# A change to a kernel

A Trainium2 kernel in raw Bass. Each change is traced through the code before it is run; then its result is given, and at the end why.

## The inputs

From the reference program:

~~~python
kernel_name = 'mk_adj_seq_d2_adj_r2_4c0839'
_drawn_inputs = setup_inputs
def setup_inputs(seed: int=0):
    np.random.seed(seed)
    _w = jnp.asarray
    def _rec_inputs():
        import jax
        import jax.numpy as jnp
        _gk = jax.random.key(seed)
        x = -0.0005207 + 1.001 * jax.random.normal(jax.random.fold_in(_gk, 1), (8, 2048, 128), jnp.float32)
        _a = jax.random.bernoulli(jax.random.fold_in(_gk, 2), 0.000976562, (8, 2048, 2048))
        _a = jnp.logical_or(_a, jnp.swapaxes(_a, -1, -2))
        _a = jnp.logical_or(_a, jnp.eye(2048, dtype=bool))
        _af = _a.astype(jnp.float32)
        _af = _af * jax.random.uniform(jax.random.fold_in(_gk, 3), (8, 2048, 2048), jnp.float32, 0.05, 1)
        adj = _af
        return (x, adj)
    x, adj = _rec_inputs()
    def _L0_gnn_setup():
        import jax, jax.numpy as jnp
        import numpy as np
        ALPHA = 0.2
        key = jax.random.key(seed)
        ks = jax.random.split(key, 6)
        B, N, F_IN, F_OUT = (4, 2048, 128, 128)
        return {'input': jax.random.normal(ks[0], (B, N, F_IN), dtype=jnp.float32), 'adj': jax.random.uniform(ks[1], (B, N, N), dtype=jnp.float32), 'W': jax.random.normal(ks[2], (F_IN, F_OUT), dtype=jnp.float32) * (np.sqrt(2.0) / np.sqrt(F_IN)), 'a1': jax.random.normal(ks[3], (F_OUT, 1), dtype=jnp.float32) * 0.1, 'a2': jax.random.normal(ks[4], (F_OUT, 1), dtype=jnp.float32) * 0.1, 'bias': jax.random.normal(ks[5], (N, F_OUT), dtype=jnp.float32) * 0.02}
    _L0_gnn_all = _L0_gnn_setup()
    _L0_gnn_in = {k: v for k, v in _L0_gnn_all.items() if k in ('W', 'a1', 'a2', 'bias')}
    del _L0_gnn_all
    def _L1_gnn_setup():
        import jax, jax.numpy as jnp
        import numpy as np
        BN_EPS = 1e-05
        key = jax.random.key(seed)
        k1, k2, k3, k4 = jax.random.split(key, 4)
        B, N, F = (4, 2048, 128)
        x = jax.random.normal(k1, (B, N, F), dtype=jnp.float32)
        adj = jax.random.uniform(k2, (B, N, N), dtype=jnp.float32)
        W = jax.random.normal(k3, (F, F), dtype=jnp.float32) * (1.0 / np.sqrt(F))
        b = jax.random.normal(k4, (F,), dtype=jnp.float32) * 0.01
        gamma = jnp.ones((F,), dtype=jnp.float32)
        beta = jnp.zeros((F,), dtype=jnp.float32)
        return {'x': x, 'adj': adj, 'W': W, 'b': b, 'gamma': gamma, 'beta': beta}
    _L1_gnn_all = _L1_gnn_setup()
    _L1_gnn_in = {k: v for k, v in _L1_gnn_all.items() if k in ('W', 'b', 'gamma', 'beta')}
    del _L1_gnn_all
    return {'x': x, 'adj': adj, 'L0_gnn_W': _L0_gnn_in['W'], 'L0_gnn_a1': _L0_gnn_in['a1'], 'L0_gnn_a2': _L0_gnn_in['a2'], 'L0_gnn_bias': _L0_gnn_in['bias'], 'L1_gnn_W': _L1_gnn_in['W'], 'L1_gnn_b': _L1_gnn_in['b'], 'L1_gnn_gamma': _L1_gnn_in['gamma'], 'L1_gnn_beta': _L1_gnn_in['beta']}
def setup_inputs(seed=0):
    import zlib
    import numpy as np
    out = dict(_drawn_inputs(seed))
    spreads = {'L1_gnn_gamma': (1.0, 0.2), 'L1_gnn_beta': (0.0, 0.1)}
    factors = {'L0_gnn_bias': 2.853, 'L1_gnn_b': 8.0}
    for name, (base, spread) in spreads.items():
        noise = np.random.default_rng([zlib.crc32(name.encode()), seed]).standard_normal(out[name].shape)
        drawn = base * np.exp(spread * noise) if base else spread * noise
        out[name] = jnp.asarray(drawn.astype(out[name].dtype))
    for name, factor in factors.items():
        out[name] = (out[name] * factor).astype(out[name].dtype)
    return out
~~~

## The kernel

This version passes the check below. Lines that stand in the diff are not repeated here, as marked.

~~~python
from contextlib import ExitStack
import concourse.bass as bass
from concourse import mybir
F32 = mybir.dt.float32
F32R = mybir.dt.float32r
ALU = mybir.AluOpType
ACT = mybir.ActivationFunctionType
# ... lines 8 to 14 stand in the diff
        self.n, self.half, self.par = n, half, par
    def next(self):
        return Batch(self.n + 1, self.half if self.par == 0 else self.half + 1, 1 - self.par)
    def prev(self):
        return Batch(self.n - 1, self.half if self.par == 1 else self.half - 1, 1 - self.par)
def build(nc, adjT, xT, biasT, W, WT, a12, W1, b1, gamma, beta, outT):
    B, F, N = xT.shape
    NT = N // P
    CH = 512
    NC = N // CH
# ... lines 25 to 37 stand in the diff
    X_STAGE = {0: slot_of(1, 0), 1: slot_of(1, 1), **{b: NT + 1 - b for b in range(2, B)}}
    STAGED = set(X_STAGE.values())
# ... lines 40 to 70 stand in the diff
        eps = sb("eps", [P, 1])
# ... lines 72 to 84 stand in the diff
        xp_stored = [sem(f"xp_stored{c}") for c in range(NC)]
        y_stored = [sem(f"y_stored{c}") for c in range(NC)]
        out_stored = sem("out_stored")
        wa_mm, f1_mm, f_mm, f_turned = sem("wa_mm"), sem("f1_mm"), sem("f_mm"), sem("f_turned")
        h_mm, sup_mm = sem("h_mm"), sem("sup_mm")
        whole_used = sem("whole_used")
        split_used = sem("split_used")
        l1_tile, l1_chunk = sem("l1_tile"), sem("l1_chunk")
        f1_out = sem("f1_out")
        hi_done, lo_done = sem("hi_done"), sem("lo_done")
        relu_out, exp_done = sem("relu_out"), sem("exp_done")
        h_out, y_out, sqrt_done, relu_done = sem("h_out"), sem("y_out"), sem("sqrt_done"), sem("relu_done")
        wa_out, f_out, row_out = sem("wa_out"), sem("f_out"), sem("row_out")
        leaky_done, score_begun = sem("leaky_done"), sem("score_begun")
        max_done, neg_done, rz_done = sem("max_done"), sem("neg_done"), sem("rz_done")
        xp_done, sup_out, stats_done = sem("xp_done"), sem("sup_out"), sem("stats_done")
        eps_set, mv_done, bn_done, sum_done = sem("eps_set"), sem("mv_done"), sem("bn_done"), sem("sum_done")
        hz_scaled = sem("hz_scaled")
        ident_set, hz_done, xb_done = sem("ident_set"), sem("hz_done"), sem("xb_done")
        def cols(c):
            return slice(c * CH, (c + 1) * CH)
        def tile_cols(t):
            return slice(t * P, (t + 1) * P)
        def adj_value(bt, t):
            if t == 0:
                return 16 * (bt.half + 1 + bt.par)
            if t < PRE:
                return 16 * (bt.n + 1)
            return 16 * (bt.n + 1 + (t in STAGED))
        def chunk_count(bt, t, c):
            return NS * bt.n + NC * SPLIT.index(t) + c + 1
        def wait_l0(eng, bt, t):
            if t in SPLIT:
                eng.wait_ge(split_used, chunk_count(bt, t, NC - 1))
            else:
                eng.wait_ge(whole_used, len(WHOLE) * bt.n + WHOLE.index(t) + 1)
        def wait_l1(eng, bt, k):
            if k == NT - 1:
# ... lines 123 to 138 stand in the diff
            return isinstance(bt.n, int) and bt.n == B - 1
        def steps(eng, step):
            step(Batch(0, 0, 0))
            with eng.Fori(0, (B - 2) // 2) as i:
                step(Batch(2 * i + 1, i, 1))
                step(Batch(2 * i + 2, i + 1, 0))
            step(Batch(B - 1, (B - 1) // 2, 1))
        loads = [(y_dram, b, "y") for b in range(B - 1)]
        order = [x for b in range(B - 1) for x in (("y", b), ("xp", b))] + [("xp", B - 1)]
        places = list(range(PRE)) + [slot_of(1, t) for t in SIGMA]
        home = dict(zip(order, places))
        earlier = {s: 0 for s in range(SLOTS)}
        for b in range(B):
            for t in range(NT):
                earlier[slot_of(b % 2, t)] += 1
        for s in STAGED:
            earlier[s] += 1
        for b in range(2, B):
            earlier[slot_of(b % 2, 1)] += 1
        block = ctx.enter_context(nc.Block())
        @block.sync
        def _(sp):
            def load_adj(bt, t):
                s = slot_of(bt.par, t)
                sp.dma_start(slots[s][:, :], adjT[bt.n, tile_cols(t), :]).then_inc(slot_loaded[s], 16)
            def load_x(b, s):
                sp.dma_start(slots[s][:, :], xT[b]).then_inc(slot_loaded[s], 16)
# ... lines 166 to 174 stand in the diff
                    sp.dma_start(xp_dram[bt.n][:, cols(c)], region[bt.par][:, cols(c)]).then_inc(xp_stored[c], 16)
            def step(bt):
                nx = bt.next()
                if is_first(bt):
                    for k in range(NT):
                        if k + 1 >= NT:
                            continue
                        t = k + 1
                        if t > 2:
                            sp.wait_ge(relu_out, t - 1)
                        if t < B:
                            load_x(t, X_STAGE[t])
                        if t in STAGED:
                            sp.wait_ge(f_mm, NT + 1 - t + 1)
# ... lines 189 to 196 stand in the diff
                        wait_l1(sp, pv, k)
                        if t >= PRE:
                            load_adj(bt, t)
                        elif not is_last(bt):
                            if t == 1:
                                load_x(nx.n, slot_of(nx.par, 1))
                            else:
                                load_adj(nx, 0)
                        if k == 7:
# ... lines 206 to 211 stand in the diff
                    for c in range(NC):
                        sp.wait_ge(y_out, NC * pv.n + c + 1)
                        sp.dma_start(y_dram[pv.n][:, cols(c)], region[pv.par][:, cols(c)]).then_inc(y_stored[c], 16)
                store_xp(bt)
                if not is_last(bt):
                    sp.wait_ge(h_mm, NC * (nx.n + 1))
                    load_adj(nx, 1)
            sp.dma_start(wt_sb[:, :], WT).then_inc(wt_loaded, 16)
            sp.dma_start(a12_sb[:, :], a12).then_inc(a12_loaded, 16)
            load_x(0, X_STAGE[0])
            sp.dma_start(w_sb[:, :], W).then_inc(w_loaded, 16)
            load_adj(Batch(0, 0, 0), 0)
            sp.dma_start(w1_sb[:, :], W1).then_inc(w1_loaded, 16)
            sp.dma_start(b1_sb[:, :], b1.partition_broadcast(P)).then_inc(b1_loaded, 16)
            sp.dma_start(gb[:, 0:1], gamma).then_inc(gb_loaded, 16)
            sp.dma_start(gb[:, 1:2], beta).then_inc(gb_loaded, 16)
            steps(sp, step)
            for c in range(NC):
                sp.wait_ge(y_stored[c], 16 * (B - 1))
                sp.wait_ge(xp_stored[c], 16 * B)
            for n, (what, b) in enumerate(order):
                if n >= PRE:
                    wait_l1(sp, Batch(B - 1, (B - 1) // 2, 1), n - PRE)
                s = home[what, b]
                src = y_dram if what == "y" else xp_dram
                sp.dma_start(slots[s][:, :], src[b]).then_inc(slot_loaded[s], 16)
            for b in [B - 1, *range(B - 1)]:
                n = 0 if b == B - 1 else b + 1
                sp.wait_ge(sum_done, n + 1)
                sp.dma_start(outT[b], slots[home["xp", b]][:, :]).then_inc(out_stored, 16)
            sp.wait_ge(out_stored, 16 * B)
        @block.tensor
        def _(pe):
            def f_columns(b):
                pe.wait_ge(slot_loaded[X_STAGE[b]], 16)
                if b > 0:
                    pe.wait_ge(f_out, b)
                for t in range(NT):
# ... lines 250 to 262 stand in the diff
                for q in range(TC):
                    mm = pe.matmul(banks[c][:, tile_cols(q)], x[:, tile_cols(TC * c + q)], w_sb[:, :],
                                   start=True, stop=True)
                mm.then_inc(h_mm, 1)
            def wait_acc0(bt, t, c):
                if t == 0 and is_first(bt):
                    pe.wait_ge(h_out, c + 1)
# ... lines 270 to 276 stand in the diff
                    wait_acc0(bt, t, c)
                    mm = pe.matmul(acc0[c][:, :], hz[e][:, :], scores[e][:, cols(c)],
                                   start=(t == 0), stop=(t == NT - 1))
                    if t in SPLIT:
                        mm.then_inc(split_used, 1)
# ... lines 282 to 295 stand in the diff
                for q in range(TC):
                    mm = pe.matmul(acc0[c][:, tile_cols(q)], region[bt.par][:, tile_cols(TC * c + q)], w1_sb[:, :],
                                   start=True, stop=True)
                mm.then_inc(sup_mm, 1)
            def layer1(bt, k, last=False):
                t = SIGMA[k]
                if k == 0 or t % TC == 0:
                    pe.wait_ge(sup_out, NC * bt.n + t // TC + 1)
                for c in range(NC):
                    if k == 0 and not last:
                        pe.wait_ge(h_out, NC * (bt.n + 1) + c + 1)
                    elif k == 0:
                        pe.wait_ge(y_out, NC * (bt.n - 1) + c + 1)
                    mm = pe.matmul(acc1[c][:, :], region[bt.par][:, tile_cols(t)],
                                   slots[slot_of(bt.par, t)][:, cols(c)], start=(k == 0), stop=(k == NT - 1))
                    if k == NT - 1:
                        mm.then_inc(l1_chunk, 1)
                if k < NT - 1:
                    mm.then_inc(l1_tile, 1)
            def step(bt):
                nx = bt.next()
                ahead = 0
                for t in range(NT):
                    if is_first(bt):
                        if t + 1 < B:
                            f_columns(t + 1)
                    else:
                        while ahead < min(t + 2 if t >= 2 else t + 1, NT):
                            layer1(bt.prev(), ahead)
                            ahead += 1
                    if t in SPLIT and not is_first(bt):
# ... lines 327 to 337 stand in the diff
                for c in range(NC):
                    if not is_last(bt):
                        make_h(nx, slots[slot_of(nx.par, 1)], acc1, c)
                    make_support(bt, c)
            pe.wait_ge(wt_loaded, 16)
# ... lines 343 to 349 stand in the diff
            f_columns(0)
            pe.wait_ge(w_loaded, 16)
            for c in range(NC):
                pe.wait_ge(f1_out, c + 1)
                make_h(Batch(0, 0, 0), slots[X_STAGE[0]], acc0, c)
            pe.wait_ge(w1_loaded, 16)
            steps(pe, step)
            for k in range(NT):
# ... lines 358 to 393 stand in the diff
                    if not isinstance(bt.n, int) or bt.n >= 2:
# ... lines 395 to 401 stand in the diff
                for c in range(NC):
                    act.copy(region[bt.par][:, cols(c)], acc1[c][:, :]).then_inc(y_out, 1)
            def step(bt):
                nx = bt.next()
                for t in range(NT):
                    exp(bt, t)
                    if t in SPLIT and not is_first(bt):
# ... lines 409 to 416 stand in the diff
                    positive_part(nx, 0)
                if not is_first(bt):
                    y_from_psum(bt.prev())
                if not is_last(bt):
                    positive_part(nx, 1)
                    h_from_psum(nx, acc1)
            first = Batch(0, 0, 0)
            for c in range(NC):
                act.wait_ge(f1_mm, c + 1)
                act.copy(f1_all[0][:, cols(c)], acc0[c][:, :]).then_inc(f1_out, 1)
            act.wait_ge(f1_out, NC)
            positive_part(first, 0)
            positive_part(first, 1)
            h_from_psum(first, acc0)
            steps(act, step)
            y_from_psum(Batch(B - 1, (B - 1) // 2, 1))
            act.wait_ge(mv_done, 1)
            act.wait_ge(eps_set, 1)
            act.activation(bn[:, 0:1], mv[:, 1:2], ACT.Sqrt, bias=eps[:, 0:1]).then_inc(sqrt_done, 1)
            act.wait_ge(bn_done, 4)
            for b in [B - 1, *range(B - 1)]:
                if b == B - 1:
                    y = region[b % 2]
                else:
                    s = home["y", b]
                    act.wait_ge(slot_loaded[s], 16 * (earlier[s] + 1))
                    y = slots[s]
                act.activation(y[:, :], y[:, :], ACT.Relu, scale=bn[:, 2:3], bias=bn[:, 3:4]).then_inc(relu_done, 1)
        @block.vector
# ... lines 446 to 485 stand in the diff
                    dve.wait_ge(y_out, NC * bt.n + c + 1)
                    dve.bn_stats(stats[:, bt.n, c, :], region[bt.par][:, cols(c)]).then_inc(stats_done, 1)
            def make_xp(bt, c):
                dve.wait_ge(split_used, chunk_count(bt, NT - 1, c))
                dve.wait_ge(xb_done, NC * bt.n + c + 1)
                dve.tensor_tensor(region[bt.par][:, cols(c)], acc0[c][:, :], region[bt.par][:, cols(c)],
                                  ALU.add).then_inc(xp_done, 1)
            def support_from_psum(bt, c):
                dve.wait_ge(sup_mm, NC * bt.n + c + 1)
                dve.wait_ge(xp_stored[c], 16 * (bt.n + 1))
                dve.tensor_tensor(region[bt.par][:, cols(c)].rearrange("p (t f) -> p t f", f=P),
                                  acc0[c][:, :].rearrange("p (t f) -> p t f", f=P),
                                  b1_sb[:, :].unsqueeze(1).to_broadcast([P, TC, P]), ALU.add).then_inc(sup_out, 1)
# ... lines 499 to 516 stand in the diff
                if not is_first(bt):
                    y_stats(bt.prev())
# ... lines 519 to 525 stand in the diff
                if not is_last(bt):
# ... lines 527 to 538 stand in the diff
            dve.bn_aggr(mv[:, :], stats[:, :, :, :].rearrange("p b c s -> p (b c s)")).then_inc(mv_done, 1)
            dve.wait_ge(gb_loaded, 32)
            dve.wait_ge(sqrt_done, 1)
            dve.reciprocal(bn[:, 1:2], bn[:, 0:1]).then_inc(bn_done, 1)
            dve.wait_ge(bn_done, 1)
            dve.tensor_tensor(bn[:, 2:3], gb[:, 0:1], bn[:, 1:2], ALU.mult).then_inc(bn_done, 1)
            dve.wait_ge(bn_done, 2)
            dve.tensor_tensor(bn[:, 0:1], mv[:, 0:1], bn[:, 2:3], ALU.mult).then_inc(bn_done, 1)
            dve.wait_ge(bn_done, 3)
            dve.tensor_tensor(bn[:, 3:4], gb[:, 1:2], bn[:, 0:1], ALU.subtract).then_inc(bn_done, 1)
            for n, b in enumerate([B - 1, *range(B - 1)]):
                s = home["xp", b]
                y = region[b % 2] if b == B - 1 else slots[home["y", b]]
                dve.wait_ge(slot_loaded[s], 16 * (earlier[s] + 1))
                dve.wait_ge(relu_done, n + 1)
                dve.tensor_tensor(slots[s][:, :], slots[s][:, :], y[:, :], ALU.add).then_inc(sum_done, 1)
# ... lines 555 to 567 stand in the diff
                scaled.then_inc(hz_scaled, 1)
# ... lines 569 to 589 stand in the diff
            pool.affine_select(out=ident[:, :], in_=ident[:, :], compare_op=ALU.not_equal, fill=1.0,
                               base=0, pattern=[[-1, P]], channel_multiplier=1).then_inc(ident_set, 1)
            steps(pool, step)
NEG_BIG = -3.4028234663852886e38
def kernel(x, adj, L0_gnn_W, L0_gnn_a1, L0_gnn_a2, L0_gnn_bias, L1_gnn_W, L1_gnn_b, L1_gnn_gamma, L1_gnn_beta):
    import numpy as np
    import concourse.bacc as bacc
    from concourse.bass_utils import run_bass_kernel_spmd
    def lay(a):
        return np.ascontiguousarray(a)
    x, adj, W = np.asarray(x), np.asarray(adj), np.asarray(L0_gnn_W)
    arrays = {
        "adjT": lay(adj.transpose(0, 2, 1)),
        "xT": lay(x.transpose(0, 2, 1)),
        "biasT": lay(np.asarray(L0_gnn_bias).T),
        "W": lay(W),
        "WT": lay(W.T),
        "a12": lay(np.concatenate([np.asarray(L0_gnn_a1), np.asarray(L0_gnn_a2)], axis=1)),
        "W1": lay(L1_gnn_W),
        "b1": lay(L1_gnn_b),
        "gamma": lay(np.asarray(L1_gnn_gamma).reshape(-1, 1)),
        "beta": lay(np.asarray(L1_gnn_beta).reshape(-1, 1)),
    }
    nc = bacc.Bacc("TRN2", target_bir_lowering=False, num_devices=1, dynamic_dma_scratch_size=SCRATCH)
    args = [nc.dram_tensor(name, a.shape, F32, kind="ExternalInput").ap() for name, a in arrays.items()]
    out = nc.dram_tensor("outT", arrays["xT"].shape, F32, kind="ExternalOutput").ap()
    build(nc, *args, out)
    r = run_bass_kernel_spmd(nc, [arrays], core_ids=[0])
    return np.ascontiguousarray(np.asarray(r.results[0]["outT"]).transpose(0, 2, 1))
~~~

## The check

Each version is built for the chip and then run in the instruction-level simulator with its race detector on. The run must end, and the outputs must be finite and agree with the reference within bounds. A version can fail by a data race, a semaphore race, a deadlock, NaN or inf, wrong values, a read of memory that it has not written, or a refusal by the build. The simulator fills memory that was never written with NaN and refuses most reads of bytes that still belong to an earlier tile.

## Change 1, to the kernel above

~~~diff
--- before.py
+++ after.py
@@ -8,7 +8,7 @@
 ALPHA = 0.2
 BN_EPS = 1e-5
 P = 128
-FA1, FA2, FB2 = range(3)
+FA1, FA2, FB2 = 2, 0, 1
 SCRATCH = 1024
 class Batch:
     def __init__(self, n, half, par):
@@ -25,13 +25,12 @@
     TC = CH // P
     PRE = 2
     SLOTS = NT + PRE
-    ER = 3
-    SR = 4
-    SPLIT = [1, 2, 4, 5, 7, 8, 10, 11, 13, 15]
+    ER = 4
+    SPLIT = [1, 3, 5, 7, 9, 11, 13, 15]
     WHOLE = [t for t in range(NT) if t not in SPLIT]
     NS = NC * len(SPLIT)
     SIGMA = list(range(PRE, NT - 2)) + [1, NT - 2, NT - 1, 0]
-    assert NT % ER == 1 and NS % ER == 1 and NT - 1 in SPLIT and 0 in WHOLE
+    assert NT % ER == 0 and len(SPLIT) % 2 == 0 and NT - 1 in SPLIT and 0 in WHOLE
     assert F == P and B == 8 and NT == 16 and sorted(SIGMA) == list(range(NT))
     def slot_of(par, t):
         return NT + t if (par and t < PRE) else t
@@ -40,31 +39,32 @@
     with ExitStack() as ctx:
         def sb(name, shape, dt=F32):
             return ctx.enter_context(nc.sbuf_tensor(name, shape, dt))
+        def sb_two_types(name, name_r, shape):
+            place = -(-nc.sbuf_base // 32) * 32
+            tensor = sb(name, shape)
+            return tensor, nc.alloc_sbuf_tensor_at(name_r, shape, F32R, offset=place)
         def sem(name):
             return ctx.enter_context(nc.semaphore(name))
         f1_rows = nc.dram_tensor("f1_rows", [B, N], F32, kind="Internal").ap()
         xp_dram = nc.dram_tensor("xp_dram", [B, P, N], F32, kind="Internal").ap()
         y_dram = nc.dram_tensor("y_dram", [B, P, N], F32, kind="Internal").ap()
         slots = [sb(f"adj_slot{s}", [P, N]) for s in range(SLOTS)]
-        scores = [sb(f"scores{e}", [P, N]) for e in range(ER)]
+        scores, exp_lo = zip(*[sb_two_types(f"scores{e}", f"exp_lo{e}", [P, N]) for e in range(ER)])
         f1_all = [sb("f1_even", [P, N]), sb("f1_odd", [P, N])]
         region = [sb("region_even", [P, N]), sb("region_odd", [P, N])]
-        bias_sb = sb("bias_sb", [P, CH])
-        exp_hi = [sb(f"exp_hi{e}", [P, CH], F32R) for e in range(ER)]
-        exp_lo = [sb(f"exp_lo{e}", [P, CH], F32R) for e in range(ER)]
-        hz = [sb(f"hz{e}", [P, P]) for e in range(ER)]
+        exp_hi = [sb(f"exp_hi{c}", [P, CH], F32R) for c in range(NC)]
+        hz, hz_lo = zip(*[sb_two_types(f"hz{e}", f"hz_lo{e}", [P, P]) for e in range(ER)])
         hz_hi = [sb(f"hz_hi{e}", [P, P], F32R) for e in range(2)]
-        hz_lo = [sb(f"hz_lo{e}", [P, P], F32R) for e in range(2)]
         w_sb = sb("w_sb", [P, P])
         w1_sb = sb("w1_sb", [P, P])
         b1_sb = sb("b1_sb", [P, P])
         a12_sb = sb("a12_sb", [P, 2])
         wa_sb = sb("wa_sb", [P, 3])
-        f12 = sb("f12", [P, B, NT, 3])
-        mx = sb("mx", [P, SR])
-        neg_mx = sb("neg_mx", [P, SR])
-        zsum = sb("zsum", [P, SR])
-        rz = sb("rz", [P, SR])
+        f12 = sb("f12", [P, B, NT, 2])
+        mx = sb("mx", [P, ER])
+        neg_mx = sb("neg_mx", [P, ER])
+        zsum = sb("zsum", [P, ER])
+        rz = sb("rz", [P, ER])
         stats = sb("stats", [P, B, NC, 6])
         mv = sb("mv", [P, 2])
         gb = sb("gb", [P, 2])
@@ -72,13 +72,15 @@
         bn = sb("bn", [P, 4])
         wt_sb = scores[ER - 1][:, 0:P]
         ident = region[1][:, 0:P]
-        f1_row = region[1][0:NT, P:2 * P]
+        f1_row = region[1][0:(B - 1) * NT, P:2 * P]
         wa1_cols = region[1][:, 2 * P:3 * P]
+        fa1 = region[1][:, 3 * P:3 * P + (B - 1) * NT]
         acc0 = [ctx.enter_context(nc.psum_tensor(f"acc0_{c}", [P, CH], F32)) for c in range(NC)]
         acc1 = [ctx.enter_context(nc.psum_tensor(f"acc1_{c}", [P, CH], F32)) for c in range(NC)]
         slot_loaded = [sem(f"slot_loaded{s}") for s in range(SLOTS)]
         wt_loaded, w_loaded, w1_loaded = sem("wt_loaded"), sem("w_loaded"), sem("w1_loaded")
-        a12_loaded, b1_loaded, bias_loaded = sem("a12_loaded"), sem("b1_loaded"), sem("bias_loaded")
+        a12_loaded, b1_loaded = sem("a12_loaded"), sem("b1_loaded")
+        bias_loaded = [sem(f"bias_loaded{c}") for c in range(NC)]
         gb_loaded = sem("gb_loaded")
         f1_stored, f1_loaded = sem("f1_stored"), [sem("f1_loaded_even"), sem("f1_loaded_odd")]
         x_loaded = [sem(f"x_loaded{c}") for c in range(NC)]
@@ -123,16 +125,11 @@
                 eng.wait_ge(l1_chunk, NC * (bt.n + 1))
             else:
                 eng.wait_ge(l1_tile, (NT - 1) * bt.n + k + 1)
-        def place(k, n):
-            return k % ER if k < n - 1 else 1
-        def user_before(k, n):
-            return next(j for j in range(k - 1, k - 2 * ER, -1) if place(j % n, n) == place(k, n))
         def wait_ring(eng, bt, t):
-            u = user_before(t, NT)
-            if u >= 0:
-                wait_l0(eng, bt, u)
+            if t >= ER:
+                wait_l0(eng, bt, t - ER)
             elif not is_first(bt):
-                wait_l0(eng, bt.prev(), u + NT)
+                wait_l0(eng, bt.prev(), t - ER + NT)
         def is_first(bt):
             return isinstance(bt.n, int) and bt.n == 0
         def is_last(bt):
@@ -166,9 +163,10 @@
             def load_residual(bt, c):
                 sp.wait_ge(hz_done, NT * bt.n + TC * (c + 1))
                 sp.dma_start(region[bt.par][:, cols(c)], xT[bt.n][:, cols(c)]).then_inc(x_loaded[c], 16)
-                if not (is_first(bt) and c == 0):
-                    sp.wait_ge(xb_done, NC * bt.n + c)
-                sp.dma_start(bias_sb[:, :], biasT[:, cols(c)]).then_inc(bias_loaded, 16)
+            def load_bias(bt):
+                sp.wait_ge(leaky_done, NT * (bt.n + 1))
+                for c in range(NC):
+                    sp.dma_start(f1_all[bt.par][:, cols(c)], biasT[:, cols(c)]).then_inc(bias_loaded[c], 16)
             def store_xp(bt):
                 for c in range(NC):
                     sp.wait_ge(xp_done, NC * bt.n + c + 1)
@@ -189,8 +187,10 @@
                         load_adj(bt, t)
                     sp.wait_ge(h_mm, NC)
                     load_adj(nx, 0)
-                    for c in range(NC):
+                    for c in range(NC - 1):
                         load_residual(bt, c)
+                    load_bias(bt)
+                    load_residual(bt, NC - 1)
                 else:
                     pv = bt.prev()
                     for k, t in enumerate(SIGMA):
@@ -206,6 +206,8 @@
                             load_residual(bt, 0)
                         if k == 11:
                             load_residual(bt, 1)
+                        if k == 13:
+                            load_bias(bt)
                         if k == 14:
                             load_residual(bt, 2)
                     load_residual(bt, 3)
@@ -250,13 +252,10 @@
                     mm = pe.matmul(acc1[0][:, 3 * t:3 * t + 3], slots[X_STAGE[b]][:, tile_cols(t)], wa_sb[:, :],
                                    start=True, stop=True)
                 mm.then_inc(f_mm, 1)
-            def turn_f1(b):
-                pe.wait_ge(f_out, b + 1)
-                if b == 1:
-                    pe.wait_ge(ident_set, 2)
-                else:
-                    pe.wait_ge(row_out, b - 1)
-                pe.transpose(acc1[1][0:NT, 0:P], f12[:, b, :, FA1], ident[:, :]).then_inc(f_turned, 1)
+            def turn_f1():
+                pe.wait_ge(f_out, B)
+                pe.wait_ge(ident_set, 2)
+                pe.transpose(acc1[1][0:(B - 1) * NT, 0:P], fa1, ident[:, :]).then_inc(f_turned, 1)
             def make_h(bt, x, banks, c):
                 if not isinstance(bt.n, int) or bt.n >= 2:
                     pe.wait_ge(y_out, NC * (bt.n - 2) + c + 1)
@@ -270,7 +269,7 @@
                 elif t == 0:
                     pe.wait_ge(sup_out, NC * (bt.n - 1) + c + 1)
             def layer0(bt, t):
-                e = place(t, NT)
+                e = t % ER
                 pe.wait_ge(exp_done, NT * bt.n + t + 1)
                 pe.wait_ge(hz_done, NT * bt.n + t + 1)
                 for c in range(NC):
@@ -282,14 +281,13 @@
                 if t in WHOLE:
                     mm.then_inc(whole_used, 1)
             def layer0_split(bt, t):
-                m = SPLIT.index(t)
+                e, m = t % ER, SPLIT.index(t)
                 pe.wait_ge(hz_done, NT * bt.n + t + 1)
                 for c in range(NC):
-                    k = place(NC * m + c, NS)
                     pe.wait_ge(lo_done, chunk_count(bt.prev(), t, c))
-                    pe.matmul(acc0[c][:, :], hz_hi[m % 2][:, :], exp_hi[k][:, :], start=False, stop=False)
-                    pe.matmul(acc0[c][:, :], hz_lo[m % 2][:, :], exp_hi[k][:, :], start=False, stop=False)
-                    pe.matmul(acc0[c][:, :], hz_hi[m % 2][:, :], exp_lo[k][:, :], start=False,
+                    pe.matmul(acc0[c][:, :], hz_lo[e][:, :], exp_hi[c][:, :], start=False, stop=False)
+                    pe.matmul(acc0[c][:, :], hz_hi[m % 2][:, :], exp_hi[c][:, :], start=False, stop=False)
+                    pe.matmul(acc0[c][:, :], hz_hi[m % 2][:, :], exp_lo[e][:, cols(c)], start=False,
                               stop=(t == NT - 1)).then_inc(split_used, 1)
             def make_support(bt, c):
                 pe.wait_ge(xp_done, NC * bt.n + c + 1)
@@ -327,11 +325,10 @@
                         layer0_split(bt, t)
                     else:
                         layer0(bt, t)
-                    if is_first(bt) and 2 <= t < B + 1:
-                        turn_f1(t - 1)
+                    if is_first(bt) and t == B - 1:
+                        turn_f1()
                 if is_first(bt):
-                    pe.wait_ge(f_out, B)
-                    pe.wait_ge(row_out, B - 1)
+                    pe.wait_ge(row_out, 1)
                     pe.wait_ge(slot_loaded[X_STAGE[1]], 16)
                 elif not is_last(bt):
                     pe.wait_ge(slot_loaded[slot_of(nx.par, 1)], 16 * nx.n)
@@ -343,7 +340,7 @@
             pe.wait_ge(a12_loaded, 16)
             pe.matmul(acc1[2][:, 0:2], wt_sb, a12_sb[:, :], start=True, stop=True).then_inc(wa_mm, 1)
             pe.wait_ge(slot_loaded[X_STAGE[0]], 16)
-            pe.wait_ge(wa_out, 3)
+            pe.wait_ge(wa_out, 4)
             for c in range(NC):
                 pe.matmul(acc0[c][:, :], wa1_cols, slots[X_STAGE[0]][:, cols(c)], start=True, stop=True)\
                     .then_inc(f1_mm, 1)
@@ -358,36 +355,33 @@
                 layer1(Batch(B - 1, (B - 1) // 2, 1), k, last=True)
         @block.scalar
         def _(act):
-            def store_f1(b):
-                act.wait_ge(row_out, b)
-                act.dma_start(f1_rows[b].rearrange("(t p) -> t p", p=P), f1_row[:, :]).then_inc(f1_stored, 16)
+            def store_f1():
+                act.wait_ge(row_out, 1)
+                act.dma_start(f1_rows[1:B].rearrange("b (t p) -> (b t) p", p=P), f1_row).then_inc(f1_stored, 16)
             def load_f1(bt):
-                if bt.par:
-                    act.wait_ge(f1_stored, 16 * (B - 1))
+                act.wait_ge(f1_stored, 16)
+                if not (isinstance(bt.n, int) and bt.n < 2):
+                    act.wait_ge(xb_done, NC * (bt.n - 1))
                 act.dma_start(f1_all[bt.par][:, :], f1_rows[bt.n].partition_broadcast(P)).then_inc(f1_loaded[bt.par], 16)
             def positive_part(bt, t):
                 if t == 0 and not is_first(bt):
                     act.wait_ge(f1_loaded[bt.par], 16 * (bt.half + bt.par))
                 if t == 0 and is_first(bt):
                     act.wait_ge(f_out, 1)
-                u = user_before(t, NT)
-                if u in SPLIT and not is_first(bt):
-                    act.wait_ge(lo_done, chunk_count(bt.prev(), u, NC - 1))
-                else:
-                    wait_ring(act, bt, t)
-                act.activation(scores[place(t, NT)][:, :], f1_all[bt.par][:, :], ACT.Relu, scale=(1 - ALPHA) / ALPHA,
+                wait_ring(act, bt, t)
+                act.activation(scores[t % ER][:, :], f1_all[bt.par][:, :], ACT.Relu, scale=(1 - ALPHA) / ALPHA,
                                bias=f12[:, bt.n, t, FB2:FB2 + 1]).then_inc(relu_out, 1)
             def exp(bt, t):
-                e, q = place(t, NT), t % SR
+                e = t % ER
                 act.wait_ge(neg_done, NT * bt.n + t + 1)
-                act.activation(scores[e][:, :], scores[e][:, :], ACT.Exp, bias=neg_mx[:, q:q + 1],
-                               accum_out=zsum[:, q:q + 1]).then_inc(exp_done, 1)
+                act.activation(scores[e][:, :], scores[e][:, :], ACT.Exp, bias=neg_mx[:, e:e + 1],
+                               accum_out=zsum[:, e:e + 1]).then_inc(exp_done, 1)
             def exp_high(bt, t):
-                e, m = place(t, NT), SPLIT.index(t)
+                e, m = t % ER, SPLIT.index(t)
                 act.wait_ge(exp_done, NT * bt.n + t + 1)
                 for c in range(NC):
-                    act.wait_ge(split_used, NS * bt.n + user_before(NC * m + c, NS) + 1)
-                    act.copy(exp_hi[place(NC * m + c, NS)][:, :], scores[e][:, cols(c)]).then_inc(hi_done, 1)
+                    act.wait_ge(split_used, NS * bt.n + NC * (m - 1) + c + 1)
+                    act.copy(exp_hi[c][:, :], scores[e][:, cols(c)]).then_inc(hi_done, 1)
             def h_from_psum(bt, banks):
                 for c in range(NC):
                     act.wait_ge(h_mm, NC * bt.n + c + 1)
@@ -395,7 +389,7 @@
                         act.wait_ge(y_stored[c], 16 * (bt.n - 1))
                         act.wait_ge(stats_done, NC * (bt.n - 2) + c + 1)
                     elif bt.n == 1 and c == 0:
-                        act.wait_ge(f1_stored, 16 * (B - 1))
+                        act.wait_ge(f1_stored, 16)
                     act.copy(region[bt.par][:, cols(c)], banks[c][:, :]).then_inc(h_out, 1)
             def y_from_psum(bt):
                 wait_l1(act, bt, NT - 1)
@@ -409,8 +403,8 @@
                         exp_high(bt, t)
                     if t + 2 < NT:
                         positive_part(bt, t + 2)
-                    if is_first(bt) and 5 <= t < B + 4:
-                        store_f1(t - 4)
+                    if is_first(bt) and t == B + 2:
+                        store_f1()
                     if t == NT - 4 and not is_last(bt):
                         load_f1(nx)
                 if not is_last(bt):
@@ -446,40 +440,40 @@
         def _(dve):
             def f_from_psum(b):
                 dve.wait_ge(f_mm, b + 1)
-                dve.tensor_copy(f12[:, b, :, :], acc1[0][:, 0:3 * NT]).then_inc(f_out, 1)
-            def row_from_psum(b):
-                dve.wait_ge(f_turned, b)
-                if b > 1:
-                    dve.wait_ge(f1_stored, 16 * (b - 1))
-                dve.tensor_copy(f1_row[:, :], acc1[1][0:NT, 0:P]).then_inc(row_out, 1)
+                f = acc1[0][:, 0:3 * NT].rearrange("p (t k) -> p t k", k=3)
+                if b > 0:
+                    dve.tensor_copy(fa1[:, (b - 1) * NT:b * NT], f[:, :, FA1])
+                dve.tensor_copy(f12[:, b, :, :], f[:, :, 0:2]).then_inc(f_out, 1)
+            def rows_from_psum():
+                dve.wait_ge(f_turned, 1)
+                dve.tensor_copy(f1_row, acc1[1][0:(B - 1) * NT, 0:P]).then_inc(row_out, 1)
             def leaky(bt, t):
-                e = place(t, NT)
+                e = t % ER
                 dve.wait_ge(relu_out, NT * bt.n + t + 1)
                 dve.scalar_tensor_tensor(out=scores[e][:, :], in0=scores[e][:, :], scalar=f12[:, bt.n, t, FA2:FA2 + 1],
                                          in1=f1_all[bt.par][:, :], op0=ALU.add, op1=ALU.add).then_inc(leaky_done, 1)
             def score(bt, t):
-                e, q, s = place(t, NT), t % SR, slot_of(bt.par, t)
+                e, s = t % ER, slot_of(bt.par, t)
                 dve.wait_ge(leaky_done, NT * bt.n + t + 1)
                 dve.wait_ge(slot_loaded[s], adj_value(bt, t))
                 dve.sem_inc(score_begun, 1)
                 dve.tensor_tensor_reduce(scores[e][:, :], scores[e][:, :], slots[s][:, :], 1.0, NEG_BIG,
-                                         ALU.mult, ALU.max, mx[:, q:q + 1]).then_inc(max_done, 1)
+                                         ALU.mult, ALU.max, mx[:, e:e + 1]).then_inc(max_done, 1)
                 dve.wait_ge(max_done, NT * bt.n + t + 1)
-                dve.tensor_scalar(neg_mx[:, q:q + 1], mx[:, q:q + 1], -1.0, None, ALU.mult).then_inc(neg_done, 1)
+                dve.tensor_scalar(neg_mx[:, e:e + 1], mx[:, e:e + 1], -1.0, None, ALU.mult).then_inc(neg_done, 1)
             def recip(bt, t):
-                q = t % SR
+                e = t % ER
                 dve.wait_ge(exp_done, NT * bt.n + t + 1)
                 wait_hz(bt, t)
-                dve.reciprocal(rz[:, q:q + 1], zsum[:, q:q + 1]).then_inc(rz_done, 1)
+                dve.reciprocal(rz[:, e:e + 1], zsum[:, e:e + 1]).then_inc(rz_done, 1)
             def wait_hz(bt, t):
-                if not (is_first(bt) and t < SR):
-                    dve.wait_ge(hz_done, NT * bt.n + t - SR + 1)
+                if not (is_first(bt) and t < ER):
+                    dve.wait_ge(hz_done, NT * bt.n + t - ER + 1)
             def exp_low(bt, t):
-                e, m = place(t, NT), SPLIT.index(t)
-                for c in range(NC):
-                    k = place(NC * m + c, NS)
+                e, m = t % ER, SPLIT.index(t)
+                for c in range(NC):
                     dve.wait_ge(hi_done, chunk_count(bt.prev(), t, c))
-                    dve.tensor_tensor(exp_lo[k][:, :], scores[e][:, cols(c)], exp_hi[k][:, :].bitcast(F32),
+                    dve.tensor_tensor(exp_lo[e][:, cols(c)], scores[e][:, cols(c)], exp_hi[c][:, :].bitcast(F32),
                                       ALU.subtract).then_inc(lo_done, 1)
             def y_stats(bt):
                 for c in range(NC):
@@ -499,18 +493,20 @@
             def step(bt):
                 nx = bt.next()
                 for t in range(NT):
-                    if t > 0 or is_first(bt):
-                        leaky(bt, t)
+                    if t + 1 < NT:
+                        leaky(bt, t + 1)
                     if t > 1 or (t == 1 and is_first(bt)):
                         recip(bt, t - 1)
+                    if t - 1 in SPLIT and not is_first(bt):
+                        exp_low(bt, t - 1)
                     if t > 0 or is_first(bt):
                         score(bt, t)
-                    if t - 1 in SPLIT and not is_first(bt):
-                        exp_low(bt, t - 1)
-                    if is_first(bt) and 2 <= t < B + 1:
-                        f_from_psum(t - 1)
-                    if is_first(bt) and 5 <= t < B + 4:
-                        row_from_psum(t - 4)
+                    if is_first(bt) and 1 <= t < B:
+                        f_from_psum(t)
+                    if is_first(bt) and t == B + 1:
+                        rows_from_psum()
+                if not is_last(bt):
+                    leaky(nx, 0)
                 recip(bt, NT - 1)
                 if not is_first(bt):
                     exp_low(bt, NT - 1)
@@ -519,7 +515,6 @@
                 for c in range(NC):
                     make_xp(bt, c)
                 if not is_last(bt):
-                    leaky(nx, 0)
                     score(nx, 0)
                 for c in range(NC):
                     support_from_psum(bt, c)
@@ -527,12 +522,14 @@
                     recip(nx, 0)
             dve.memset(eps[:, :], BN_EPS).then_inc(eps_set, 1)
             dve.wait_ge(wa_mm, 1)
-            dve.tensor_scalar(wa_sb[:, FA1:FA2 + 1], acc1[2][:, 0:2], ALPHA, None, ALU.mult).then_inc(wa_out, 1)
+            dve.tensor_scalar(wa_sb[:, FA1:FA1 + 1], acc1[2][:, 0:1], ALPHA, None, ALU.mult).then_inc(wa_out, 1)
+            dve.tensor_scalar(wa_sb[:, FA2:FA2 + 1], acc1[2][:, 1:2], ALPHA, None, ALU.mult).then_inc(wa_out, 1)
             dve.tensor_scalar(wa_sb[:, FB2:FB2 + 1], acc1[2][:, 1:2], 1 - ALPHA, None, ALU.mult).then_inc(wa_out, 1)
-            dve.wait_ge(wa_out, 1)
+            dve.wait_ge(wa_out, 3)
             dve.tensor_copy(wa1_cols, wa_sb[:, FA1:FA1 + 1].to_broadcast([P, P])).then_inc(wa_out, 1)
             f_from_psum(0)
             dve.wait_ge(b1_loaded, 16)
+            leaky(Batch(0, 0, 0), 0)
             steps(dve, step)
             y_stats(Batch(B - 1, (B - 1) // 2, 1))
             dve.wait_ge(stats_done, NC * B)
@@ -555,13 +552,13 @@
         @block.gpsimd
         def _(pool):
             def scale_h(bt, t):
-                e, q = place(t, NT), t % SR
+                e = t % ER
                 pool.wait_ge(rz_done, NT * bt.n + t + 1)
                 if t % TC == 0:
                     pool.wait_ge(h_out, NC * bt.n + t // TC + 1)
                 wait_ring(pool, bt, t)
                 scaled = pool.tensor_tensor(hz[e][:, :], region[bt.par][:, tile_cols(t)],
-                                            rz[:, q:q + 1].to_broadcast([P, P]), ALU.mult)
+                                            rz[:, e:e + 1].to_broadcast([P, P]), ALU.mult)
                 if t in WHOLE or is_first(bt):
                     scaled.then_inc(hz_done, 1)
                     return
@@ -569,21 +566,22 @@
                 m = SPLIT.index(t)
                 pool.wait_ge(split_used, NS * bt.n + NC * (m - 1))
                 pool.tensor_tensor(hz_hi[m % 2][:, :], region[bt.par][:, tile_cols(t)],
-                                   rz[:, q:q + 1].to_broadcast([P, P]), ALU.mult).then_inc(hz_scaled, 1)
+                                   rz[:, e:e + 1].to_broadcast([P, P]), ALU.mult).then_inc(hz_scaled, 1)
                 pool.wait_ge(hz_scaled, 2 * (len(SPLIT) * (bt.n - 1) + m + 1))
-                pool.tensor_tensor(hz_lo[m % 2][:, :], hz[e][:, :], hz_hi[m % 2][:, :].bitcast(F32),
+                pool.tensor_tensor(hz_lo[e][:, :], hz[e][:, :], hz_hi[m % 2][:, :].bitcast(F32),
                                    ALU.subtract).then_inc(hz_done, 1)
             def add_bias(bt, c):
                 pool.wait_ge(x_loaded[c], 16 * (bt.n + 1))
-                pool.wait_ge(bias_loaded, 16 * (NC * bt.n + c + 1))
+                pool.wait_ge(bias_loaded[c], 16 * (bt.n + 1))
                 pool.tensor_tensor(region[bt.par][:, cols(c)], region[bt.par][:, cols(c)],
-                                   bias_sb[:, :], ALU.add).then_inc(xb_done, 1)
+                                   f1_all[bt.par][:, cols(c)], ALU.add).then_inc(xb_done, 1)
             def step(bt):
                 for t in range(NT):
                     scale_h(bt, t)
-                    if t == NT - 4 and not is_first(bt):
+                    if t == NT - 2 and not is_first(bt):
                         add_bias(bt, 0)
-                for c in range(0 if is_first(bt) else 1, NC):
+                        add_bias(bt, 1)
+                for c in range(0 if is_first(bt) else 2, NC):
                     add_bias(bt, c)
             pool.memset(ident[:, :], 0.0).then_inc(ident_set, 1)
             pool.wait_ge(ident_set, 1)
~~~

### Trace

**1. The hunks in order.**
- `FA1, FA2, FB2 = 2, 0, 1`: column order of `wa_sb` and `f12`.
- `ER` 3 to 4, `SR` gone, `SPLIT` becomes the eight odd tiles, so `NS` is 32.
- `sb_two_types`: F32R views `exp_lo`, `hz_lo` over `scores`, `hz`. `exp_hi` becomes four chunks, `bias_sb` goes, `f12` narrows to 2.
- `f1_row` grows to 112 partitions; `fa1` is columns 384:496 of `region[1]`; `bias_loaded` becomes four semaphores.
- `place`/`user_before` go; `wait_ring` uses `t - ER`.
- `load_bias` puts the bias in `f1_all`; one `turn_f1`, one `store_f1`, one `rows_from_psum`.
- `layer0_split`, `exp_high` and `exp_low` are re-indexed.
- Vector step reordered: `leaky` one tile ahead, `exp_low` before `score`.
- `wa_out` now reaches 4; Pool adds bias chunks 0 and 1 at t=14.

**2. Does it fit?** Bytes per partition: slots 147456, scores 32768 (180224), `f1_all` 16384 (196608), regions 16384 (212992), `exp_hi` 8192 (221184), `hz` 2048 (223232), `hz_hi` 1024 (224256), `w`/`w1`/`b1` 1536 (225792), `a12` and `wa` padded to 32 each (225856), `f12` 8·16·2·4 = 1024 (226880), the four ring statistics 128 (227008), `stats` 768 (227776), `mv`/`gb`/`eps`/`bn` 128 (227904), scratch 1024 (228928). The Trainium skill gives 224 KiB active, 229376, so 448 remain. The old total was 227904. Whether the builder reserves more is not printed. Each `place` is rounded to 32 and every earlier size is a multiple of 32, so the views coincide with their tensors.

**3. Scores ring and the in-place low part.** Suspicion: does `exp_low` overwrite scores somebody still needs? Batch 1, t=1, e=1: `exp` raises `exp_done` to 18; `exp_high` waits for 18 and copies chunk c to `exp_hi[c]`; `exp_low` waits `hi_done` ≥ c+1 and writes `exp_lo[1][:, cols(c)]` over its own `in0`, same element for same element. PE reads only `exp_lo` there and waits `lo_done` c+1. The next writer is `positive_part(1, 5)`, whose `wait_ring` waits `split_used` 32+0+4 = 36, raised by the third matmul of chunk 3. At t=0 of batch 2 it waits tile 12 of batch 1; 16 is a multiple of 4, so the ring continues.

**4. `exp_hi` and `hz_hi` reuse.** `split_used, NS * bt.n + NC * (m - 1) + c + 1`: batch 1, m=0, c=0 gives 29, chunk 0 of tile 15 in batch 0, where `layer0` also increments for split tiles. For m=1, c=2 it gives 35, the third chunk of tile 1. Pool's `NS * bt.n + NC * (m - 1)` for m=2 is 36: tile 1, the previous user of `hz_hi[0]`, is done; for m=0 it is 28, all of m=6, the same parity. `hz_lo[e]` is rewritten only after `wait_ring`, and `hz_scaled` orders its two producers before the subtraction. The Trainium skill says matmuls complete in program order, so the third matmul's increment covers the other two.

**5. Operands of the split matmuls.** All three products pair F32R with F32R. `hz_lo` and `exp_lo` are written through their F32R names before PE reads them. hi·hi + lo·hi + hi·lo is the old sum in another order. Tile 0 is whole and starts the accumulation.

**6. f1 gathering.** `f_from_psum(b)` writes `fa1[:, (b-1)*16 : b*16]`, then `f12` with `f_out`. The first copy carries no increment: is its write covered? It precedes an incrementing instruction on the same engine, and the Trainium skill describes that queue as strict FIFO; nothing on the Vector engine reads `fa1`. `turn_f1` waits `f_out` 8 and `ident_set` 2, giving [112, 128] in `acc1[1]` from [128, 112]. Row (b-1)·16+t matches `f1_rows[1:B]` as `(b t) p`. Batch 0 gets f1 from `wa1_cols`, which is copied after `wa_out` 3; PE waits 4. `acc1[0]` and `acc1[1]` are reused after `f_out` 8 and `row_out` 1, `acc1[2]` after `wa_out` 4.

**7. `region[1]` overlays.** `ident` 0:128, `f1_row` 128:256, `wa1_cols` 256:384, `fa1` 384:496: disjoint, all in chunk 0. The first overwrite, `h_from_psum` for batch 1 with c=0, waits `f1_stored` 16, which follows `row_out`, `f_turned` and `f_out`.

**8. First-batch progress.** `f_from_psum(t)` now runs at step t and needs `f_columns(t)`, issued by PE at its t-1 after `layer0(t-2)`, which needs `recip(t-2)` from Vector step t-1. That is earlier, so no cycle. `f_columns(7)` waits `f_out` 7 from step 6. `turn_f1` follows `layer0(7)`, whose `recip(7)` is in step 8; `rows_from_psum` is in step 9; `store_f1` is after `exp(10)`, `load_f1` at t=12. SP's staged adjacency tile 10 waits `f_mm` 8, reached at PE t=6.

**9. Leaky one ahead: a cycle?** Vector step t needs relu t+1, issued after `exp(t-1)` and `exp_high(t-1)`. That relu waits layer 0 of t-3; `exp_high` waits the split at t-3; both need `recip(t-3)` and `exp_low(t-3)`, in step t-2. At the boundary `leaky(nx, 0)` needs `positive_part(nx, 0)`, after `exp(15)` and `exp_high(15)`, waiting tiles 12 and 13; neither needs `recip(15)`. In the first batch `leaky` 0 stands before `steps`, and relu 0 and 1 are both issued before `h_from_psum`.

**10. Bias in `f1_all`.** Could the DMA land under a reader? `load_bias(bt)` waits `leaky_done` 16(n+1), all sixteen leakies; each waited its relu, so Scalar's reads are finished too. `load_f1` for batch 2 waits `xb_done` 4, every bias addition of batch 0. For batch 7 it waits 24, batches 0 to 5. `bias_loaded[c]` rises 16 per batch, and the next batch's load needs leakies that follow `make_xp`, which waits `xb_done`; two loads on one semaphore cannot overlap.

**11. Does SP's new wait block a needed load?** At k=13 SP has issued tile 14, then waits for leaky 15; tile 15 comes at k=14. Leaky 15 is in Vector step 14 ahead of `score(14)`. It needs relu 15, after `exp(13)`, hence tile 13, loaded at k=11. `wait_l1` for k=13 is met before PE t=12. Pool stops at t=14 for chunks 0 and 1, with residuals from k=7 and k=11; leaky 15 precedes `recip(14)`, which Pool's t=14 needs, so SP gets through. `load_residual(3)` waits `hz_done` of tile 15, issued after the two additions. In the first batch the order is residuals 0 to 2, bias, residual 3, and Pool adds last.

**12. Small rings.** `mx`, `zsum` and `rz` keep four entries. `score(t)` follows relu t, which Scalar issues after `exp(t-4)`. `wt_sb` now lies in `scores[3]`, first overwritten at Scalar t=1, after the chain `wa_mm`, `wa_out`, `f1_mm`.

**13. Weighing.** No step ended in a fault. The riskiest new access is the bias DMA into `f1_all[bt.par]`, closed by `sp.wait_ge(leaky_done, NT * (bt.n + 1))` in front and the `xb_done` wait in `load_f1` behind. Remaining doubt lies in the 448 bytes of slack and the builder's treatment of overlapping views. The forecast is that the version should pass.

Verdict before the run: it passes the check (chance of passing: 84 in 100).

### Result

The version passed the check.

## Why change 1 passed

A near version deadlocked:

~~~text
DeadlockException: Deadlock detected!
simulate(): machine quiescent with 51 timeline(s) still parked — deadlock:
  core 0 I-2343: parked on SemWait { wait: SyncWait { sync_type: semaphore, id: 166, ant_name: Some("neg_done"), wait_mode: sem_ge_imm, wait_value: Some(5), wait_reg: None }, receive_overhead_ns: 8 }
  core 0 I-3407: parked on SemWait { wait: SyncWait { sync_type: semaphore, id: 144, ant_name: Some("f_turned"), wait_mode: sem_ge_imm, wait_value: Some(1), wait_reg: None }, receive_overhead_ns: 7 }
[cut]
~~~

From that version to this one (the hunks that bear on the fault; 12 others are left out):

~~~diff
--- before.py
+++ after.py
@@ -64,5 +62,4 @@
         wa_sb = sb("wa_sb", [P, 3])
         f12 = sb("f12", [P, B, NT, 2])
-        fa1 = sb("fa1", [P, NT])
         mx = sb("mx", [P, ER])
         neg_mx = sb("neg_mx", [P, ER])
@@ -76,11 +73,13 @@
         wt_sb = scores[ER - 1][:, 0:P]
         ident = region[1][:, 0:P]
-        f1_row = region[1][0:NT, P:2 * P]
+        f1_row = region[1][0:(B - 1) * NT, P:2 * P]
         wa1_cols = region[1][:, 2 * P:3 * P]
+        fa1 = region[1][:, 3 * P:3 * P + (B - 1) * NT]
         acc0 = [ctx.enter_context(nc.psum_tensor(f"acc0_{c}", [P, CH], F32)) for c in range(NC)]
         acc1 = [ctx.enter_context(nc.psum_tensor(f"acc1_{c}", [P, CH], F32)) for c in range(NC)]
         slot_loaded = [sem(f"slot_loaded{s}") for s in range(SLOTS)]
         wt_loaded, w_loaded, w1_loaded = sem("wt_loaded"), sem("w_loaded"), sem("w1_loaded")
-        a12_loaded, b1_loaded, bias_loaded = sem("a12_loaded"), sem("b1_loaded"), sem("bias_loaded")
+        a12_loaded, b1_loaded = sem("a12_loaded"), sem("b1_loaded")
+        bias_loaded = [sem(f"bias_loaded{c}") for c in range(NC)]
         gb_loaded = sem("gb_loaded")
         f1_stored, f1_loaded = sem("f1_stored"), [sem("f1_loaded_even"), sem("f1_loaded_odd")]
@@ -252,11 +253,8 @@
                                    start=True, stop=True)
                 mm.then_inc(f_mm, 1)
-            def turn_f1(b):
-                pe.wait_ge(f_out, b + 1)
-                if b == 1:
-                    pe.wait_ge(ident_set, 2)
-                else:
-                    pe.wait_ge(row_out, b - 1)
-                pe.transpose(acc1[1][0:NT, 0:P], fa1[:, :], ident[:, :]).then_inc(f_turned, 1)
+            def turn_f1():
+                pe.wait_ge(f_out, B)
+                pe.wait_ge(ident_set, 2)
+                pe.transpose(acc1[1][0:(B - 1) * NT, 0:P], fa1, ident[:, :]).then_inc(f_turned, 1)
             def make_h(bt, x, banks, c):
                 if not isinstance(bt.n, int) or bt.n >= 2:
@@ -328,9 +326,8 @@
                     else:
                         layer0(bt, t)
-                    if is_first(bt) and 2 <= t < B + 1:
-                        turn_f1(t - 1)
+                    if is_first(bt) and t == B - 1:
+                        turn_f1()
                 if is_first(bt):
-                    pe.wait_ge(f_out, B)
-                    pe.wait_ge(row_out, B - 1)
+                    pe.wait_ge(row_out, 1)
                     pe.wait_ge(slot_loaded[X_STAGE[1]], 16)
                 elif not is_last(bt):
@@ -444,13 +442,10 @@
                 dve.wait_ge(f_mm, b + 1)
                 f = acc1[0][:, 0:3 * NT].rearrange("p (t k) -> p t k", k=3)
-                if b > 1:
-                    dve.wait_ge(f_turned, b - 1)
-                dve.tensor_copy(fa1[:, :], f[:, :, FA1])
+                if b > 0:
+                    dve.tensor_copy(fa1[:, (b - 1) * NT:b * NT], f[:, :, FA1])
                 dve.tensor_copy(f12[:, b, :, :], f[:, :, 0:2]).then_inc(f_out, 1)
-            def row_from_psum(b):
-                dve.wait_ge(f_turned, b)
-                if b > 1:
-                    dve.wait_ge(f1_stored, 16 * (b - 1))
-                dve.tensor_copy(f1_row[:, :], acc1[1][0:NT, 0:P]).then_inc(row_out, 1)
+            def rows_from_psum():
+                dve.wait_ge(f_turned, 1)
+                dve.tensor_copy(f1_row, acc1[1][0:(B - 1) * NT, 0:P]).then_inc(row_out, 1)
             def leaky(bt, t):
                 e = t % ER
@@ -507,8 +502,8 @@
                     if t > 0 or is_first(bt):
                         score(bt, t)
-                    if is_first(bt) and 2 <= t < B + 1:
-                        f_from_psum(t - 1)
-                    if is_first(bt) and 5 <= t < B + 4:
-                        row_from_psum(t - 4)
+                    if is_first(bt) and 1 <= t < B:
+                        f_from_psum(t)
+                    if is_first(bt) and t == B + 1:
+                        rows_from_psum()
                 if not is_last(bt):
                     leaky(nx, 0)
~~~

The easiest place to break was the gathering of f1 in the first batch. PE reuses `acc1[0]` for each batch's projections, so `f_columns(b)` holds `pe.wait_ge(f_out, b)`. That is safe only while the Vector copy that raises `f_out` needs nothing from later PE work.

The near version broke this. Its `fa1` held one batch, so `f_from_psum(2)` had `dve.wait_ge(f_turned, b - 1)` before the copy, a wait for 1. That increment comes from `turn_f1(1)`, which PE issues at t=2 behind `f_columns(3)`. `f_columns(3)` waits for `f_out` 3, which only `f_from_psum(2)` raises: a cycle.

The message fits. The parked `f_turned` 1 is likely that Vector wait. `neg_done` 5 belongs to `score(4)`, one Vector step later. `row_from_psum(1)` also waits for 1 but stands after `score(4)`. PE's own wait is not in the printed part.

This version gives each batch its own columns, `fa1[:, (b - 1) * NT:b * NT]`, so the copy needs no `f_turned`. One `turn_f1` waits `f_out` 8 at t=7, behind the last `f_columns(7)` of t=6. The rule, that a wait must not depend on work queued behind it, comes from the code's issue order and the message.

The trace in hindsight. The forecast was right. Step 8 decided it: `f_from_psum(t)` in Vector step t needs only `f_columns(t)`, issued at PE t-1, and step 6 traced the single turn after `f_out` 8.

Step 11 is false in "met before PE t=12". With `min(t + 2 if t >= 2 else t + 1, NT)`, t=11 stops after k=12, and k=13 is issued inside t=12, ahead of `layer0(12)`. The conclusion stands.

The result settles for the checker the 448 spare bytes, the overlapping F32R views, and the `fa1` copy without its own increment. That last point rested in step 6 on FIFO order, which is not by itself completion order; on a chip it is not run.

To carry over. When a staging buffer is shared between batches, follow the wait guarding its reuse to its increment and check that the incrementing instruction is not queued behind one waiting for this very copy. Separate columns per batch remove that wait.
